# A change to a kernel

A Trainium2 kernel in raw Bass. Each change is traced through the code before it is run; then its result is given, and at the end why.

## The inputs

From the reference program:

~~~python
kernel_name = 'mk_macaron_d1_jaxref_r4_6b8d65'
~~~

The reference program's inputs, by name, type and shape:

~~~text
L0_attn_x: float32 [2, 2048, 256]
L0_attn_wq: float32 [16, 256, 16]
L0_attn_bq: float32 [16, 1, 16]
L0_attn_wk: float32 [16, 256, 16]
L0_attn_bk: float32 [16, 1, 16]
L0_attn_wv: float32 [16, 256, 16]
L0_attn_bv: float32 [16, 1, 16]
L0_attn_wo: float32 [256, 256]
L0_attn_bo: float32 [256]
L0_ffn_k0: bool [512, 1024]
L0_ffn_k1: bool [1024, 1024]
L0_ffn_k2: bool [1024, 256]
L0_ffn_s0: float32 []
L0_ffn_s1: float32 []
L0_ffn_s2: float32 []
~~~

## The kernel

This version passes the check below. Parts that the changes do not touch are left out, as marked.

~~~python
from contextlib import ExitStack
from dataclasses import dataclass, replace
import concourse.bass as bass
from concourse import mybir
F32 = mybir.dt.float32
F16 = mybir.dt.float16
BF16 = mybir.dt.bfloat16
U8 = mybir.dt.uint8
I32 = mybir.dt.int32
ACT = mybir.ActivationFunctionType
ALU = mybir.AluOpType
AX = mybir.AxisListType
P = 128
BANK = 512
EPS = 1e-5
@dataclass
class Step:
    kind: str
    u: int = 0
    m: int = 0
    on_act: bool = True
    lo: int = 0
# ... lines 23 to 31 left out
    mate: object = None
    def last(self):
        return self.hi == self.n
FILLS = {
# ... lines 36 to 47 left out
class Numbers:
    def __init__(self):
        self.mm = self.act = self.dve = self.turn = 0
        self.held = [(0, 0)] * 8
    def lay(self, s, ring):
        n, _, helped, alone = FILLS[s.kind]
        s.lo, s.hi, s.n = 0, n, n
        s.bank = ring[self.turn % len(ring)]
        self.turn += 1
        s.free_act, s.free_dve = self.held[s.bank]
        add_act, add_dve = helped if s.on_act else alone
        self.mm, self.act, self.dve = self.mm + 1, self.act + add_act, self.dve + add_dve
        s.mm, s.act, s.dve, s.hi_dve = self.mm, self.act, self.dve, self.dve - 1
        self.held[s.bank] = (self.act if add_act else 0, self.dve if add_dve else 0)
def build(nc, x, wq, bq, wk, bk, wv, bv, wo_t, bo, k0, k1, k2, s0, s1, s2, out):
    batches, seq, dim = x.shape
    heads = bq.shape[0]
    hd = dim // heads
    hidden = k1.shape[0]
    tokens = batches * seq
    blocks = tokens // BANK
    tpb = BANK // P
    kd = dim // P
    kh = hidden // P
    hpt = P // hd
    va = hd + 1
    key_tiles = seq // P
    qblocks = seq // BANK
    per_bank = BANK // dim
    assert qblocks == 4 and kd == 2 and hd == 16 and heads == 16 and batches == 2
    ACT0_SCALE = 64.0
    ACT1_SCALE = 1.0 / 16.0
    SAFE_SCORE = 60.0
    score_scale = float(hd) ** -0.5
    SAFE_NORMS = 0.98 * SAFE_SCORE * 2.0 / score_scale
    QK_SCALE = 1024.0
    RING = 4
    PROB_SLOTS = 8
    GROUP = 4
    BESIDE = 8.0
    groups = batches * qblocks * heads // GROUP
    group_steps = key_tiles // 2
    att_steps = groups * group_steps
    block_groups = heads // GROUP
    WHOLE = [0, 1, 2, 3, 5, 6, 7]
    SHARED = [5, 6, 7]
    O_BANK = 4
    def qkv(u):
        return [Step("qk", u, 0), Step("qk", u, 1), Step("qk", u, 2), Step("sq", u, 0), Step("qk", u, 3),
                Step("sq", u, 1), Step("v", u, 0), Step("sq", u, 2), Step("v", u, 1), Step("sq", u, 3)]
    def norm_turn(kind, u):
        return [Step("norm", u, kind), Step("xn", u, kind)]
    def turns(kind, u):
        return [Step(kind, u, k) for k in range(kd)]
    def from_attention(u):
        return ([Step("fetch", u, half) for half in range(kd)],
                [Step("heads", u, c) for c in range(kd * tpb)], [Step("out", u, m) for m in range(2)])
    def layers(u, ahead, behind):
        steps, divide, project = [], [], []
        after = behind is not None and behind < blocks
        if after:
            steps += norm_turn(1, behind)
        elif behind == blocks:
            steps.append(Step("peak"))
        if ahead is not None:
            if ahead >= blocks:
                fetch, divide, project = from_attention(ahead)
                steps += fetch
        early = after and behind % qblocks == qblocks - 1
        for m in range(kh):
            if m == 2 and ahead is not None and ahead < blocks:
                steps += norm_turn(0, ahead)
            if early and m == (4 if ahead < blocks else 2):
                steps += turns("turn_at", behind) + qkv(behind)
                if behind == qblocks - 1:
                    steps.append(Step("stage"))
            if project and m == kh - 2:
                steps += project + norm_turn(2, ahead)
            if m == kh - 2:
                if ahead is not None and not project:
                    steps += turns("turn_x", ahead)
                if after and not early:
                    steps += turns("turn_at", behind)
            steps.append(Step("l2", u, m))
            if m in (1, 3):
                steps += divide[2 * m - 2:2 * m + 2]
        if project:
            steps += turns("turn_x", ahead)
        if ahead is not None:
            steps += [Step("l1", ahead, m) for m in range(kh)]
        if after and not early:
            steps += qkv(behind)
        if behind == blocks:
            steps.append(Step("range", blocks - 1))
        return steps + [Step("l3", u, t) for t in range(tpb // per_bank)] + [Step("load", u + RING - 1)]
    side = norm_turn(0, 0) + [Step("w0", 0, 0)] + turns("turn_x", 0) + [Step("w0", 0, 1), Step("w1")]
    side += [Step("l1", 0, m) for m in range(kh)]
    for u in range(2 * blocks):
        side += layers(u, u + 1 if u + 1 < 2 * blocks else None, u - 1 if 0 < u <= blocks + 1 else None)
    side = [s for s in side if s.kind != "load" or s.u < 2 * blocks]
    numbers = Numbers()
    work = []
    find = {}
    def lay(s, ring, on_act):
        s.on_act = on_act
        if s.kind in FILLS:
            numbers.lay(s, ring)
        find[s.kind, s.u, s.m] = s
        work.append(s)
    while not (side[0].kind == "l2" and side[0].u == qblocks + 1):
        lay(side.pop(0), WHOLE, True)
    scores_free = max(numbers.held[b][0] for b in range(4)), max(numbers.held[b][1] for b in range(4))
    def lay_idle(n):
        while side and side[0].kind not in FILLS:
            s = side[0]
            if s.kind == "fetch" and n <= group_steps * (block_groups * (s.u - blocks) + 2 * (s.m + 1)):
                break
            lay(side.pop(0), SHARED, False)
    def lay_pair(slots):
        s, t = side[0], side[1]
        if not s.n:
            for half in (s, t):
                half.on_act = False
                numbers.lay(half, SHARED)
                find[half.kind, half.u, half.m] = half
            s.hi = 0
        lo, s.hi = s.hi, s.hi + slots
        work.append(replace(s, lo=lo, hi=s.hi, n=2 * s.n, mate=t))
        if s.hi < 2 * s.n:
            return False
        s.lo, s.hi = 0, s.n
        work.append(replace(t, lo=t.n, hi=t.n))
        del side[0:2]
        return True
    def paired():
        return side and side[0].kind in ("l1", "l2") and side[0].m % 2 == 0 and side[1].kind == side[0].kind
    def lay_values(n):
        work.append(Step("values", n))
        if (n + 1) % group_steps == 0:
            work.append(Step("o", n // group_steps))
    credit = 0.0
    for n in range(att_steps):
        work.append(Step("att", n))
        work.append(Step("score", n, 0))
        lay_idle(n)
        if paired():
            first = 5 if side[0].kind == "l2" else 4
            lay_pair(first)
            work.append(Step("score", n, 1))
            lay_pair(8 - first)
            work.append(Step("score", n, 2))
            if n:
                lay_values(n - 1)
            credit = 0.0
        else:
            if n:
                lay_values(n - 1)
            work += [Step("score", n, 1), Step("score", n, 2)]
            credit += BESIDE
            while credit > 0 and side and side[0].kind in FILLS and (not paired() or side[0].lo < side[0].hi < side[0].n):
                s = side[0]
                if not s.n:
                    s.on_act = False
                    numbers.lay(s, SHARED)
                    find[s.kind, s.u, s.m] = s
                    s.hi = 0
                cost = FILLS[s.kind][1]
                lo = s.hi
                while s.hi < s.n and credit > 0:
                    s.hi += 1
                    credit -= cost
                work.append(replace(s, lo=lo))
                if s.hi == s.n:
                    s.lo = 0
                    side.pop(0)
                    lay_idle(n)
        if n == group_steps * (groups // 2 - 1):
            assert ("v", blocks - 1, 1) in find
    work.append(Step("values", att_steps - 1))
    work.append(Step("o", groups - 1))
    if side[0].n and side[0].hi < side[0].n or side[0].kind == side[1].kind and side[1].n:
        if side[1].n:
            lay_pair(2 * side[0].n - side[0].hi)
        else:
            s = side.pop(0)
            work.append(replace(s, lo=s.hi, hi=s.n))
            s.lo, s.hi = 0, s.n
    work.append(Step("att_end"))
    tail_at = len(work)
    while side:
        lay(side.pop(0), WHOLE, True)
    done_fast = (numbers.mm, numbers.act, numbers.dve)
    again_a, again_b = len(work), 0
    redo = 2 * blocks
    for i in range(blocks):
        if i + 1 < RING:
            lay(Step("load", redo + i), WHOLE, True)
    for i in range(blocks):
        u = redo + i
        for s in norm_turn(1, u) + turns("turn_at", u) + [Step("gqk", u, n) for n in range(2 * kd)] + [
                Step("v", u, 0), Step("v", u, 1)]:
            lay(s, WHOLE, True)
        lay(Step("load", u + RING - 1), WHOLE, True)
    again_b = len(work)
    done_inputs = (numbers.mm, numbers.act, numbers.dve)
    redo_out = redo + blocks
    for i in range(blocks):
        u = redo_out + i
        fetch, divide, project = from_attention(u)
        for s in fetch + divide + project + norm_turn(2, u) + turns("turn_x", u) + [Step("l1", u, m) for m in range(kh)] + [
                Step("l2", u, m) for m in range(kh)] + [Step("l3", u, t) for t in range(tpb // per_bank)]:
            lay(s, WHOLE, True)
        if u + RING - 1 < redo_out + blocks:
            lay(Step("load", u + RING - 1), WHOLE, True)
    def block_of(u):
        return u % blocks
    pair_no = {mm: no + 1 for no, mm in enumerate(s.mm for s in work if s.mate and s.last())}
    norm_no, turned = {}, []
    for s in work:
        if s.kind == "norm":
            norm_no[s.u, s.m] = len(turned)
            turned.append(find["turn_at" if s.m == 1 else "turn_x", s.u, kd - 1].mm)
    stores, last_norm = {}, {}
    for s in work:
        if s.kind == "l3":
            stores[s.u] = 1
        if s.kind == "norm":
            last_norm[s.u] = norm_no[s.u, s.m]
    def stores_until(u):
        return 32 * sum(stores.get(v, 0) for v in range(u % RING, u + 1, RING))
    with ExitStack() as ctx:
        def sb(name, shape, dt):
            return ctx.enter_context(nc.sbuf_tensor(name, shape, dt))
        def sem(name):
            return ctx.enter_context(nc.semaphore(name))
        pe, dve, act, pool, sp = nc.tensor, nc.vector, nc.scalar, nc.gpsimd, nc.sync
        psum = ctx.enter_context(nc.psum_tensor("psum", [P, 8, BANK], F32))
        x_sb = sb("x_sb", [P, RING, tpb, dim], F32)
        v_sb = sb("v_sb", [P, tokens // P, heads, va], F32)
        w0 = sb("w0", [P, kd, hidden], F16)
        w1 = sb("w1", [P, kh, hidden], F16)
        w2 = sb("w2", [P, kh, dim], F16)
        wq_sb = sb("wq_sb", [P, kd, dim], F32)
        wk_sb = sb("wk_sb", [P, kd, dim], F32)
        wv_sb = sb("wv_sb", [P, kd, dim], F32)
        wo_sb = sb("wo_sb", [P, kd, dim], F32)
# ... lines 294 to 297 left out
        h0_hi = sb("h0_hi", [P, kh, BANK], F16)
        h0_lo = sb("h0_lo", [P, kh, BANK], F16)
# ... lines 300 to 305 left out
        xt_hi = sb("xt_hi", [P, kd, BANK], F16)
        xt_lo = sb("xt_lo", [P, kd, BANK], F16)
        at = sb("at", [P, kd, BANK], F32)
        piece = sb("piece", [P, 2 * kd, 2, BANK], F16)
        square = sb("square", [P, 2, BANK], BF16)
        att_t = sb("att_t", [P, kd, BANK], F32)
# ... lines 312 to 332 left out
        def internal(name, shape, dt):
            return nc.dram_tensor(name, shape, dt, kind="Internal").ap()
# ... lines 335 to 351 left out
        w0_done, w1_act, w1_dve, w2_done, qk_scaled = (
            sem(n) for n in ("w0_done", "w1_act", "w1_dve", "w2_done", "qk_scaled"))
        mm_done, act_done, dve_done = sem("mm_done"), sem("act_done"), sem("dve_done")
        ln, ln_x, squared, peaked, bo_added, halves = (
            sem(n) for n in ("ln", "ln_x", "squared", "peaked", "bo_added", "halves"))
        qk_sem, exp_sem, pv_sem = sem("qk"), sem("exp"), sem("pv")
        o_copied, den_inv, att_ready = sem("o_copied"), sem("den_inv"), sem("att_ready")
# ... lines 359 to 361 left out
        CONSTS = 6
        IDENT = 3
        SCALARS = 10
        WEIGHTS_IN = 16 * 10
        LN_STEPS = 2 * tpb + 14
        STAGE = 16 * 2 * 2 * GROUP
        O_MOVE = 16 * 2 * GROUP
        O_ZEROED = 1
# ... lines 370 to 373 left out
        def wait_hi(engine, s):
            if s.on_act:
                engine.wait_ge(act_done, s.act)
            else:
                engine.wait_ge(dve_done, s.hi_dve)
        def x_loads(u):
            return u // RING + 1 - (u % RING == 0)
        def load_x(u):
            i = block_of(u)
            ts = slice(i * tpb, (i + 1) * tpb)
            sp.dma_start(x_sb[:, u % RING], (x_tiles if u < blocks else x1_tiles)[:, ts, :]).then_inc(x_in[u % RING], 16)
        def act_loads():
            for n, s in enumerate((s0, s1, s2)):
                act.dma_start(scal[:, n:n + 1], s.broadcast_to((P, 1))).then_inc(scal_in, 16)
            for k in range(kd):
                act.dma_start(k0_raw[:, k::kd, :], k0.rearrange("(h k p) n -> p k h n", p=P, k=kd)[:, k]
                              ).then_inc(k0_in[k], 16)
        def sp_loads():
# ... lines 392 to 396 left out
            for dst, src in ((wq_sb, wq), (wk_sb, wk), (wv_sb, wv), (wo_sb, wo_t)):
                sp.dma_start(dst[:], src.rearrange("(k p) n -> p k n", p=P)).then_inc(weights_in, 16)
            for dst, src in ((bq_sb, bq), (bk_sb, bk)):
                for k in range(kd):
# ... lines 401 to 425 left out
        def pool_scalars():
# ... lines 427 to 432 left out
            w1_factor = ACT1_SCALE / ACT0_SCALE
            pool.tensor_scalar(scal[:, 12:13], scal[:, 6:7], 2.0 * ACT0_SCALE, None, ALU.mult).then_inc(scal_done, 1)
            pool.tensor_scalar(scal[:, 13:14], scal[:, 7:8], 2.0 * w1_factor, None, ALU.mult).then_inc(scal_done, 1)
            pool.tensor_scalar(scal[:, 14:15], scal[:, 7:8], -w1_factor, None, ALU.mult).then_inc(scal_done, 1)
            pool.tensor_tensor(scal[:, 9:12], scal[:, 0:3], scal[:, 6:9], ALU.mult).then_inc(scal_done, 1)
            pool.wait_ge(scal_done, 7)
# ... lines 439 to 444 left out
        def dve_w0(m):
            cols = slice(m * hidden // 2, (m + 1) * hidden // 2)
            for k in range(kd):
                dve.wait_ge(k0_in[k], 16)
                dve.tensor_tensor(w0[:, k, cols], k0_raw[:, k, cols], k0_raw[:, kd + k, cols], ALU.subtract
                                  ).then_inc(w0_done, 1)
        def dve_w1():
            dve.wait_ge(k1_in, 16)
            for k in range(1, kh, 2):
                dve.tensor_scalar(w1[:, k, :], k1_raw[:, k, :], scal[:, 13:14], scal[:, 14:15], ALU.mult, ALU.add
                                  ).then_inc(w1_dve, 1)
        def act_w1():
            act.wait_ge(k1_in, 16)
            act.wait_ge(scal_done, SCALARS)
            for k in range(0, kh, 2):
                act.activation(w1[:, k, :], k1_raw[:, k, :], ACT.Identity, scale=scal[:, 13:14], bias=scal[:, 14:15]
                               ).then_inc(w1_act, 1)
        def pe_steps(steps):
            for s in steps:
                if s.kind == "att":
# ... lines 465 to 476 left out
        def pe_fill(s):
# ... lines 478 to 483 left out
            for j in range(s.lo, s.hi):
# ... lines 485 to 490 left out
                elif s.kind == "l1":
                    half, k = divmod(j, kd)
                    if m == 0 and half == 0:
                        wait_hi(pe, find["turn_x", u, k])
                        if u == 0:
                            pe.wait_ge(w0_done, k + 1)
                    if u == 0 and m == kh // 2 and j < kd:
                        pe.wait_ge(w0_done, kd + k + 1)
                    if m == 0 and half == 1:
                        pe.wait_ge(dve_done, find["turn_x", u, k].dve)
                    mm = pe.matmul(psum[:, bank, :], w0[:, k, m * P:(m + 1) * P], (xt_hi, xt_lo)[half][:, k, :],
                                   start=(j == 0), stop=(j == s.n - 1))
                elif s.kind == "l2":
                    half, k = divmod(j, kh)
                    if m == 0 and half == 0:
                        wait_hi(pe, find["l1", u, k])
                        if u == 0 and k % 2 == 0:
                            pe.wait_ge(w1_act, k // 2 + 1)
                        if u == 0 and k % 2 == 1:
                            pe.wait_ge(w1_dve, k // 2 + 1)
                    if m == 0 and half == 1:
                        pe.wait_ge(dve_done, find["l1", u, k].dve)
                    mm = pe.matmul(psum[:, bank, :], w1[:, k, m * P:(m + 1) * P], (h0_hi, h0_lo)[half][:, k, :],
                                   start=(j == 0), stop=(j == s.n - 1))
                elif s.kind == "l3":
                    t, jj = divmod(j, 2 * kh)
                    half, k = divmod(jj, kh)
                    if m == 0 and t == 0 and half == 0:
                        wait_hi(pe, find["l2", u, k])
                        if u == 0:
                            pe.wait_ge(w2_done, 1)
                    if m == 0 and t == 0 and half == 1:
                        pe.wait_ge(dve_done, find["l2", u, k].dve)
                    tile = m * per_bank + t
                    mm = pe.matmul(psum[:, bank, t * dim:(t + 1) * dim], (h1_hi, h1_lo)[half][:, k, tile * P:(tile + 1) * P],
                                   w2[:, k, :], start=(jj == 0), stop=(jj == 2 * kh - 1))
                elif s.kind in ("qk", "gqk"):
                    if m == 0:
# ... lines 529 to 531 left out
                        else:
                            pe.wait_ge(dve_done, turn.dve)
                        pe.wait_ge(qk_scaled, 4)
                    w, half = (wq_sb, wk_sb)[m % 2], m // 2
                    mm = pe.matmul(psum[:, bank, :], w[:, j, half * P:(half + 1) * P], at[:, j, :],
# ... lines 537 to 541 left out
                elif s.kind in ("v", "out"):
                    t, k = divmod(j, kd)
                    tile = m * per_bank + t
                    if s.kind == "out" and j == 0:
                        pe.wait_ge(att_ready, ready_after(u, m))
                    src, w = (at, wv_sb) if s.kind == "v" else (att_t, wo_sb)
                    mm = pe.matmul(psum[:, bank, t * dim:(t + 1) * dim], src[:, k, tile * P:(tile + 1) * P],
                                   w[:, k, :], start=(k == 0), stop=(k == kd - 1))
                elif s.kind == "range":
                    pe.wait_ge(peaked, 3)
                    mm = pe.transpose(psum[0:1, bank, 0:P], flag_f[:, kd:kd + 1], ident[:])
            if s.last():
                mm.then_inc(mm_done, 1)
        def out_no(u):
            return u - blocks if u < redo else u - redo_out + blocks
        def ready_after(u, m):
            return 2 * tpb * out_no(u) + tpb + per_bank * (m + 1)
        def pe_pair(s):
            u, n = s.u, s.mate.n
            if s.lo == 0:
                for bank in (s, s.mate):
                    if bank.free_act:
                        pe.wait_ge(act_done, bank.free_act)
                    if bank.free_dve:
                        pe.wait_ge(dve_done, bank.free_dve)
            for i in range(s.lo, s.hi):
                turned, j = divmod(i, n)
                half, k = divmod(j, n // 2)
                if i == n:
                    pe.wait_ge(halves, 2 * pair_no[s.mm])
                if s.m == 0 and not turned:
                    before = find["turn_x" if s.kind == "l1" else "l1", u, k]
                    if half == 0:
                        wait_hi(pe, before)
                    else:
                        pe.wait_ge(dve_done, before.dve)
                w = (w0 if s.kind == "l1" else w1)[:, k, :]
                a = ((xt_hi, xt_lo) if s.kind == "l1" else (h0_hi, h0_lo))[half][:, k, :]
                for bank, first in ((s, 0), (s.mate, 1)):
                    r = (first + turned) % 2
                    rows = slice(64 * r, 64 * r + 64)
                    mm = pe.matmul(psum[:, bank.bank, :], w[rows, bank.m * P:(bank.m + 1) * P], a[rows, :],
                                   start=(i == 0), stop=(i == 2 * n - 1))
                    if i == n - 1:
                        mm.then_inc(halves, 1)
                    if i == 2 * n - 1:
                        mm.then_inc(mm_done, 1)
        def pe_scores(n, tile, pair):
            g, tp = divmod(n, group_steps)
            t = 2 * tp + tile
            e = 4 * n + 2 * tile + pair
            if e >= 2:
                pe.wait_ge(exp_sem, e - 1)
            slot = g % 2 * 2 + pair
            for r in range(2):
                rows = slice(64 * r, 64 * r + 64)
                mm = pe.matmul(psum[:, 2 * pair + r, :], k_st[rows, slot, t * P:(t + 1) * P], q_st[rows, slot, :],
                               start=True, stop=True)
            mm.then_inc(qk_sem, 1)
        def pe_values(n):
            g, tp = divmod(n, group_steps)
            b, g4 = g // (qblocks * block_groups), g % block_groups
            for tile in range(2):
                t = 2 * tp + tile
                if t == 0:
                    pe.wait_ge(o_copied, O_ZEROED + g)
                    pe.wait_ge(dve_done, find["v", (b + 1) * qblocks - 1, 1].dve)
                for j in range(GROUP):
                    e = 4 * n + 2 * tile + j // 2
# ... lines 611 to 615 left out
        def pe_attention(n):
            if n == 0:
                pe.wait_ge(act_done, scores_free[0])
                pe.wait_ge(dve_done, scores_free[1])
            if n % group_steps == 0:
                g = n // group_steps
                pe.wait_ge(staged[g % 2], STAGE * (g // 2 + 1))
        def act_steps(steps):
            for s in steps:
                u, m, bank = s.u, s.m, s.bank
# ... lines 626 to 631 left out
                elif s.kind == "turn_x":
                    act.wait_ge(mm_done, s.mm)
                    act.activation(xt_hi[:, m, :], psum[:, bank, :], ACT.Copy).then_inc(act_done, 1)
                elif s.kind == "turn_at":
                    act.wait_ge(mm_done, s.mm)
                    act.activation(at[:, m, :], psum[:, bank, :], ACT.Copy).then_inc(act_done, 1)
                elif s.kind in ("l1", "l2"):
                    hi = (h0_hi if s.kind == "l1" else h1_hi)[:, m, :]
                    act.wait_ge(mm_done, s.mm)
                    act.activation(hi, psum[:, bank, :], ACT.Relu).then_inc(act_done, 1)
                elif s.kind == "qk":
                    act.wait_ge(qk_scaled, 4)
                    act.wait_ge(mm_done, s.mm)
                    if u:
# ... lines 646 to 656 left out
        def act_attention(n):
            for tile in range(2):
                for pair in range(2):
                    e = 4 * n + 2 * tile + pair
                    act.wait_ge(qk_sem, e + 1)
                    if e >= PROB_SLOTS:
                        act.wait_ge(pv_sem, (e - PROB_SLOTS) // 2 + 1)
                    act.activation(prob[:, e % PROB_SLOTS], psum[:, 2 * pair:2 * pair + 2, :], ACT.Exp,
                                   scale=score_scale / QK_SCALE ** 2).then_inc(exp_sem, 1)
        def dve_steps(steps):
            for s in steps:
                u, m, bank = s.u, s.m, s.bank
# ... lines 669 to 684 left out
                elif s.kind == "turn_x":
                    if s.on_act:
                        dve.wait_ge(act_done, s.act)
                    else:
                        dve.wait_ge(mm_done, s.mm)
                        dve.tensor_copy(xt_hi[:, m, :], psum[:, bank, :]).then_inc(dve_done, 1)
                        dve.wait_ge(dve_done, s.hi_dve)
                    dve.tensor_tensor(xt_lo[:, m, :], psum[:, bank, :], xt_hi[:, m, :], ALU.subtract).then_inc(dve_done, 1)
                elif s.kind == "turn_at":
                    if not s.on_act:
                        dve.wait_ge(mm_done, s.mm)
                        dve.tensor_copy(at[:, m, :], psum[:, bank, :]).then_inc(dve_done, 1)
                elif s.kind in ("l1", "l2"):
                    hi, lo = (h0_hi, h0_lo) if s.kind == "l1" else (h1_hi, h1_lo)
                    if s.on_act:
                        dve.wait_ge(act_done, s.act)
                    else:
                        dve.wait_ge(mm_done, s.mm)
                        dve.tensor_scalar(hi[:, m, :], psum[:, bank, :], 0.0, None, ALU.max).then_inc(dve_done, 1)
                        dve.wait_ge(dve_done, s.hi_dve)
                    dve.scalar_tensor_tensor(lo[:, m, :], psum[:, bank, :], 0.0, hi[:, m, :], ALU.max, ALU.subtract
# ... lines 706 to 710 left out
                elif s.kind == "qk":
                    bias = (bq_sb, bk_sb)[m % 2][:, m // 2:m // 2 + 1]
                    dve.wait_ge(qk_scaled, 4)
                    if s.on_act:
                        dve.wait_ge(act_done, s.act)
                    else:
                        dve.wait_ge(mm_done, s.mm)
                        dve.wait_ge(piece_out[m], 16 * u)
                        dve.tensor_scalar(piece[:, m, 0, :], psum[:, bank, :], bias, None, ALU.add).then_inc(dve_done, 1)
                        dve.wait_ge(dve_done, s.hi_dve)
                    dve.scalar_tensor_tensor(piece[:, m, 1, :], psum[:, bank, :], bias, piece[:, m, 0, :],
# ... lines 722 to 738 left out
        def dve_norm(s):
            u, n = s.u, norm_no[s.u, s.m]
            m, base = moment[:, n % 2], LN_STEPS * n
            if s.m == 2:
                dve.wait_ge(dve_done, find["out", u, 1].dve)
            elif s.m == 1 and u < blocks:
                dve.wait_ge(dve_done, find["l3", u, 1].dve)
            elif u:
                dve.wait_ge(x_in[u % RING], 16 * x_loads(u))
            for t in range(tpb):
                if u == 0:
                    dve.wait_ge(x0_in[t], 16)
                dve.bn_stats(stats[:, t, :], x_sb[:, u % RING, t, :]).then_inc(ln, 1)
            dve.wait_ge(ln, base + tpb)
            for t in range(tpb):
                dve.bn_aggr(m[:, t, :], stats[:, t, :]).then_inc(ln, 1)
            dve.wait_ge(ln, base + 2 * tpb)
            var, minus_half, square_y, factor = (root[:, k, :] for k in range(4))
            dve.tensor_scalar(var, m[:, :, 1], EPS, None, ALU.add).then_inc(ln, 1)
            dve.wait_ge(ln, base + 2 * tpb + 1)
            dve.tensor_scalar(root_i[:, 0, :], var.bitcast(I32), 1, None, ALU.logical_shift_right).then_inc(ln, 1)
            dve.tensor_scalar(minus_half, var, -0.5, None, ALU.mult).then_inc(ln, 1)
            dve.wait_ge(ln, base + 2 * tpb + 3)
            dve.tensor_scalar(root_i[:, 1, :], root_i[:, 0, :], -1.0, float(0x5f3759df), ALU.mult, ALU.add).then_inc(ln, 1)
            y = root_i[:, 1, :].bitcast(F32)
            for k in range(3):
# ... lines 765 to 776 left out
                to = rstd[:, n % 2, :] if k == 2 else root[:, 4, :] if k == 0 else root_i[:, 0, :].bitcast(F32)
                dve.scalar_tensor_tensor(to, factor, 1.5, y, ALU.add, ALU.mult).then_inc(ln, 1)
                y = to
        def dve_xn(s):
            u, n = s.u, norm_no[s.u, s.m]
            dve.wait_ge(ln, LN_STEPS * (n + 1))
            if n >= 2:
                dve.wait_ge(mm_done, turned[n - 2])
            for t in range(tpb):
                dve.tensor_scalar(xn[:, n % 2, t, :], x_sb[:, u % RING, t, :], moment[:, n % 2, t, 0:1],
                                  rstd[:, n % 2, t:t + 1], ALU.subtract, ALU.mult).then_inc(ln_x, 1)
        def dve_heads(s):
            half, c = divmod(s.m, tpb)
            no = out_no(s.u)
            cols = slice(c * P, (c + 1) * P)
            dve.wait_ge(att_in[half], 16 * 2 * (no + 1))
            dve.reciprocal(den_t[:, half, cols], den_t[:, half, cols]).then_inc(den_inv, 1)
            dve.wait_ge(den_inv, 2 * tpb * no + s.m + 1)
            dve.tensor_tensor(att_t[:, half, cols], att_t[:, half, cols], den_t[:, half, cols], ALU.mult
                              ).then_inc(att_ready, 1)
        def dve_o(g):
            dve.wait_ge(pv_sem, key_tiles * (g + 1))
            if g >= 2:
                dve.wait_ge(o_out[g % 2], O_MOVE * (g // 2))
            dve.tensor_copy(o_sb[:, g % 2, :], psum[:, O_BANK, :]).then_inc(o_copied, 1)
        def dve_peak():
            dve.wait_ge(dve_done, find["sq", blocks - 1, 2 * kd - 1].dve)
            dve.tensor_reduce(peak[:], norms[:], AX.X, ALU.max).then_inc(peaked, 1)
            dve.wait_ge(peaked, 1)
            dve.tensor_tensor(flag_f[:, 0:kd], peak[:, 0, :], peak[:, 1, :], ALU.add).then_inc(peaked, 1)
            dve.wait_ge(peaked, 2)
            dve.reduce_max(flag_f[:, kd:kd + 1], flag_f[:, 0:kd], AX.X).then_inc(peaked, 1)
        def dve_range(s):
            dve.wait_ge(mm_done, s.mm)
            dve.reduce_max(flag_f[0:1, 0:1], psum[0:1, s.bank, 0:P], AX.X).then_inc(dve_done, 1)
            dve.wait_ge(dve_done, s.dve - 2)
            dve.tensor_scalar(flag_f[0:1, 1:2], flag_f[0:1, 0:1], SAFE_NORMS * QK_SCALE ** 2, None, ALU.is_le
                              ).then_inc(dve_done, 1)
            dve.wait_ge(dve_done, s.dve - 1)
            dve.tensor_scalar(flag[:], flag_f[0:1, 1:2], -1.0, 1.0, ALU.mult, ALU.add).then_inc(dve_done, 1)
        def pool_steps(steps):
            for s in steps:
                u, m = s.u, s.m
                if s.kind == "qk" and s.last():
                    wait_hi(pool, s)
                    if 2 * kd * u + m >= 2:
                        v, k = (u, m - 2) if m >= 2 else (u - 1, m + 2)
                        pool.wait_ge(mm_done, find["sq", v, k].mm)
                    pool.tensor_tensor(square[:, m % 2, :], piece[:, m, 0, :], piece[:, m, 0, :], ALU.mult
                                       ).then_inc(squared, 1)
                elif s.kind == "out" and m == 0 and s.lo == 0:
                    pool.wait_ge(x_in[u % RING], 16 * x_loads(u))
                    pool.tensor_tensor(x_sb[:, u % RING], x_sb[:, u % RING],
                                       bo_sb[:].unsqueeze(1).broadcast_to((P, tpb, dim)), ALU.add).then_inc(bo_added, 1)
        def sp_steps(steps):
            for s in steps:
                u, m = s.u, s.m
                if s.kind == "att":
                    if s.u % group_steps == 0:
                        g = s.u // group_steps
                        if g + 1 < groups:
                            sp_stage(g + 1)
                elif s.kind == "o":
                    sp_o(u)
                elif s.kind == "stage":
                    sp_stage(u)
                elif s.kind == "load":
                    sp_load(u)
                elif s.kind == "fetch":
                    sp_fetch(u, m)
                elif s.kind not in FILLS or not s.last():
                    continue
# ... lines 849 to 857 left out
                elif s.kind == "l3":
                    ts = slice(block_of(u) * tpb + m * per_bank, block_of(u) * tpb + (m + 1) * per_bank)
                    sp.wait_ge(dve_done, s.dve)
                    sp.dma_start((x1_tiles if u < blocks else out_tiles)[:, ts, :],
                                 x_sb[:, u % RING, m * per_bank:(m + 1) * per_bank, :]).then_inc(x_out[u % RING], 16)
        def sp_load(u):
            old = u - RING
            if old >= 0:
                if stores_until(old):
                    sp.wait_ge(x_out[old % RING], stores_until(old))
                sp.wait_ge(ln_x, tpb * (last_norm[old] + 1))
            if u >= blocks:
                i = block_of(u)
                sp.wait_ge(x_out[i % RING], stores_until(i))
            load_x(u)
        def sp_stage(g):
# ... lines 874 to 882 left out
            for j in range(GROUP):
                slot, row = g % 2 * 2 + j // 2, 64 * (j % 2)
                hrows = slice((GROUP * g4 + j) * hd, (GROUP * g4 + j + 1) * hd)
                for c in range(2):
                    rows = slice(row + 2 * c * hd, row + 2 * (c + 1) * hd)
                    sp.dma_start(k_st[rows, slot, :], qk_dram[1, c:c + 1, hrows, keys].broadcast_to((2, hd, seq))
                                 ).then_inc(staged[g % 2], 16)
                    sp.dma_start(q_st[rows, slot, :], qk_dram[0, :, hrows, queries]).then_inc(staged[g % 2], 16)
        def sp_o(g):
            qb, g4 = divmod(g, block_groups)
            cols = slice(qb * BANK, (qb + 1) * BANK)
            sp.wait_ge(o_copied, O_ZEROED + g + 1)
            for j in range(GROUP):
                h = GROUP * g4 + j
                sp.dma_start(att_dram[h * hd:(h + 1) * hd, cols], o_sb[32 * j:32 * j + hd, g % 2, :]
                             ).then_inc(o_out[g % 2], 16)
                sp.dma_start(den_dram[h:h + 1, cols], o_sb[32 * j + hd:32 * j + va, g % 2, :]).then_inc(o_out[g % 2], 16)
        def sp_fetch(u, half):
            i, no = block_of(u), out_no(u)
# ... lines 902 to 908 left out
            if no:
                before = find["out", u - 1 if u != redo_out else redo - 1, 1]
                sp.wait_ge(mm_done, before.mm)
            cols = slice(i * BANK, (i + 1) * BANK)
            hs = P // hd
            sp.dma_start(att_t[:, half, :], att_dram[half * P:(half + 1) * P, cols]).then_inc(att_in[half], 16)
            sp.dma_start(den_t[:, half, :], den_dram[half * hs:(half + 1) * hs, cols].unsqueeze(1).broadcast_to(
                (hs, hd, BANK))).then_inc(att_in[half], 16)
# ... lines 917 to 924 left out
        G_IN = 16 * 2
        G_PE = key_tiles + 1 + key_tiles * qblocks
        G_MAX = key_tiles + 1
        def g_piece(m):
            return prob[:, m // 2, m % 2, :]
        def sp_maxima():
            for n, (b, h) in enumerate(all_heads):
# ... lines 932 to 944 left out
                for qb in range(qblocks):
                    cols = slice(b * seq + qb * BANK, b * seq + (qb + 1) * BANK)
                    sp.wait_ge(g_o, n * qblocks + qb + 1)
                    sp.dma_start(att_dram[hrows, cols], go[0:hd, qb % 2, :]).then_inc(g_out[qb % 2], 16)
                    sp.dma_start(den_dram[h:h + 1, cols], go[hd:va, qb % 2, :]).then_inc(g_out[qb % 2], 16)
        def pe_maxima():
            for n, (b, h) in enumerate(all_heads):
# ... lines 952 to 977 left out
        def pe_maxima_values(n, b, h, qb, t):
            e = (n * qblocks + qb) * key_tiles + t
            pe.wait_ge(g_exp, e + 1)
            if t == 0 and n * qblocks + qb >= 2:
                pe.wait_ge(g_o, n * qblocks + qb - 1)
            pe.matmul(psum[0:va, 4 + qb % 2, :], v_sb[:, b * key_tiles + t, h, :], gp[:, e % 4, :],
                      start=(t == 0), stop=(t == key_tiles - 1)).then_inc(g_pv, 1)
        def act_maxima():
            for n in range(len(all_heads)):
                for qb in range(qblocks):
                    for t in range(key_tiles):
                        e = (n * qblocks + qb) * key_tiles + t
                        act.wait_ge(g_pe, G_PE * n + key_tiles + 1 + qb * key_tiles + t + 1)
                        if e >= 4:
                            act.wait_ge(g_pv, e - 3)
                        act.activation(gp[:, e % 4, :], psum[:, t % 2, :], ACT.Exp,
                                       scale=score_scale / QK_SCALE ** 2).then_inc(g_exp, 1)
# ... lines 995 to 1069 left out
def kernel(**inputs):
# ... lines 1071 to 1073 left out
    def features_first(w):
        return np.ascontiguousarray(np.asarray(w).transpose(1, 0, 2)).reshape(w.shape[1], -1)
# ... lines 1076 to 1087 left out
    args = [nc.dram_tensor(n, v.shape, mybir.dt.from_np(v.dtype), kind="ExternalInput").ap()
            for n, v in arrays.items()]
    shape = a["attn_x"].shape
    result = nc.dram_tensor("out_y", shape, F32, kind="ExternalOutput").ap()
# ... lines 1092 to 1095 left out
~~~

## The check

Each version is built for the chip and then run in the instruction-level simulator with its race detector on. The run must end, and the outputs must be finite and agree with the reference within bounds. A version can fail by a data race, a semaphore race, a deadlock, NaN or inf, wrong values, a read of memory that it has not written, or a refusal by the build. The simulator fills memory that was never written with NaN and refuses most reads of bytes that still belong to an earlier tile. The race detector takes semaphore waits and drains, with what follows from them, as order. Queue order serves between TensorE's matmuls and transposes, except in the row-tile case below; on another engine it does not order a compute instruction's write after an earlier compute instruction's read, whatever the distance. It also counts as data races, when nothing orders them, two engines on one PSUM bank and 32-partition quadrant, reads included; two matmuls from different row tiles of one tiling mode into one bank and quadrant; and two Pool instructions in which different Q7 cores both read or both write the same 16 partitions, the cores being counted from each operand's start partition. A wait on an engine's compute instruction covers its earlier compute instructions. Most reads of SBUF or PSUM bytes last written under another tensor's name are refused, padding included.

## Change 1, to the kernel above

~~~diff
--- before.py
+++ after.py
@@ -1,3 +1,4 @@
+import math
 from contextlib import ExitStack
 from dataclasses import dataclass, replace
 import concourse.bass as bass
@@ -84,7 +85,6 @@
     RING = 4
     PROB_SLOTS = 8
     GROUP = 4
-    BESIDE = 8.0
     groups = batches * qblocks * heads // GROUP
     group_steps = key_tiles // 2
     att_steps = groups * group_steps
@@ -92,9 +92,10 @@
     WHOLE = [0, 1, 2, 3, 5, 6, 7]
     SHARED = [5, 6, 7]
     O_BANK = 4
-    def qkv(u):
-        return [Step("qk", u, 0), Step("qk", u, 1), Step("qk", u, 2), Step("sq", u, 0), Step("qk", u, 3),
-                Step("sq", u, 1), Step("v", u, 0), Step("sq", u, 2), Step("v", u, 1), Step("sq", u, 3)]
+    def projections(u):
+        return [Step("qk", u, n) for n in range(2 * kd)] + [Step("v", u, m) for m in range(2)]
+    def squares(u, pair):
+        return [Step("sq", u, 2 * pair), Step("sq", u, 2 * pair + 1)]
     def norm_turn(kind, u):
         return [Step("norm", u, kind), Step("xn", u, kind)]
     def turns(kind, u):
@@ -114,32 +115,38 @@
                 fetch, divide, project = from_attention(ahead)
                 steps += fetch
         early = after and behind % qblocks == qblocks - 1
+        first = 4 if u < blocks else 2
         for m in range(kh):
             if m == 2 and ahead is not None and ahead < blocks:
                 steps += norm_turn(0, ahead)
-            if early and m == (4 if ahead < blocks else 2):
-                steps += turns("turn_at", behind) + qkv(behind)
+            if early and m == first:
+                steps += turns("turn_at", behind)
+            if early and m == first + 2:
+                steps += projections(behind)
                 if behind == qblocks - 1:
                     steps.append(Step("stage"))
             if project and m == kh - 2:
                 steps += project + norm_turn(2, ahead)
-            if m == kh - 2:
-                if ahead is not None and not project:
-                    steps += turns("turn_x", ahead)
-                if after and not early:
-                    steps += turns("turn_at", behind)
             steps.append(Step("l2", u, m))
             if m in (1, 3):
                 steps += divide[2 * m - 2:2 * m + 2]
-        if project:
+        if after and not early:
+            steps += turns("turn_at", behind)
+        if ahead is not None:
             steps += turns("turn_x", ahead)
+        steps.append(Step("l3", u, 0))
+        if after:
+            if not early:
+                steps += projections(behind)
+            steps += squares(behind, 0)
+        if behind == blocks:
+            steps.append(Step("range", blocks - 1))
+        steps.append(Step("l3", u, 1))
+        if after:
+            steps += squares(behind, 1)
         if ahead is not None:
             steps += [Step("l1", ahead, m) for m in range(kh)]
-        if after and not early:
-            steps += qkv(behind)
-        if behind == blocks:
-            steps.append(Step("range", blocks - 1))
-        return steps + [Step("l3", u, t) for t in range(tpb // per_bank)] + [Step("load", u + RING - 1)]
+        return steps + [Step("load", u + RING - 1)]
     side = norm_turn(0, 0) + [Step("w0", 0, 0)] + turns("turn_x", 0) + [Step("w0", 0, 1), Step("w1")]
     side += [Step("l1", 0, m) for m in range(kh)]
     for u in range(2 * blocks):
@@ -157,6 +164,8 @@
     while not (side[0].kind == "l2" and side[0].u == qblocks + 1):
         lay(side.pop(0), WHOLE, True)
     scores_free = max(numbers.held[b][0] for b in range(4)), max(numbers.held[b][1] for b in range(4))
+    PAIRS = {"l1": (4, 4), "l2": (5, 3), "qk": (1, 1), "v": (2, 2), "out": (2, 2)}
+    PART = 10.5
     def lay_idle(n):
         while side and side[0].kind not in FILLS:
             s = side[0]
@@ -166,72 +175,70 @@
     def lay_pair(slots):
         s, t = side[0], side[1]
         if not s.n:
-            for half in (s, t):
-                half.on_act = False
-                numbers.lay(half, SHARED)
-                find[half.kind, half.u, half.m] = half
+            for bank in (s, t):
+                bank.on_act = False
+                numbers.lay(bank, SHARED)
+                find[bank.kind, bank.u, bank.m] = bank
             s.hi = 0
         lo, s.hi = s.hi, s.hi + slots
         work.append(replace(s, lo=lo, hi=s.hi, n=2 * s.n, mate=t))
-        if s.hi < 2 * s.n:
-            return False
-        s.lo, s.hi = 0, s.n
-        work.append(replace(t, lo=t.n, hi=t.n))
-        del side[0:2]
-        return True
-    def paired():
-        return side and side[0].kind in ("l1", "l2") and side[0].m % 2 == 0 and side[1].kind == side[0].kind
-    def lay_values(n):
-        work.append(Step("values", n))
-        if (n + 1) % group_steps == 0:
-            work.append(Step("o", n // group_steps))
-    credit = 0.0
+        if s.hi == 2 * s.n:
+            s.lo, s.hi = 0, s.n
+            work.append(replace(t, lo=t.n, hi=t.n))
+            del side[0:2]
+    def lay_single(passes):
+        while passes > 0 and side and side[0].kind in FILLS and side[0].kind not in PAIRS:
+            s = side[0]
+            if not s.n:
+                s.on_act = False
+                numbers.lay(s, SHARED)
+                find[s.kind, s.u, s.m] = s
+                s.hi = 0
+            lo = s.hi
+            while s.hi < s.n and passes > 0:
+                s.hi += 1
+                passes -= FILLS[s.kind][1]
+            work.append(replace(s, lo=lo))
+            if s.hi == s.n:
+                s.lo = 0
+                side.pop(0)
+                lay_idle(n)
+    def singles():
+        total = 0
+        for s in side:
+            if s.kind in PAIRS or s.kind == "fetch":
+                break
+            if s.kind in FILLS:
+                matmuls, cost, _, _ = FILLS[s.kind]
+                total += cost * (matmuls - s.hi)
+        return total
     for n in range(att_steps):
         work.append(Step("att", n))
         work.append(Step("score", n, 0))
         lay_idle(n)
-        if paired():
-            first = 5 if side[0].kind == "l2" else 4
-            lay_pair(first)
-            work.append(Step("score", n, 1))
-            lay_pair(8 - first)
-            work.append(Step("score", n, 2))
-            if n:
-                lay_values(n - 1)
-            credit = 0.0
+        if side[0].kind in PAIRS:
+            for between, slots in enumerate(PAIRS[side[0].kind]):
+                lay_pair(slots)
+                work.append(Step("score", n, 1 + between))
         else:
-            if n:
-                lay_values(n - 1)
+            total = singles()
+            if total:
+                lay_single(total / math.ceil(total / PART))
             work += [Step("score", n, 1), Step("score", n, 2)]
-            credit += BESIDE
-            while credit > 0 and side and side[0].kind in FILLS and (not paired() or side[0].lo < side[0].hi < side[0].n):
-                s = side[0]
-                if not s.n:
-                    s.on_act = False
-                    numbers.lay(s, SHARED)
-                    find[s.kind, s.u, s.m] = s
-                    s.hi = 0
-                cost = FILLS[s.kind][1]
-                lo = s.hi
-                while s.hi < s.n and credit > 0:
-                    s.hi += 1
-                    credit -= cost
-                work.append(replace(s, lo=lo))
-                if s.hi == s.n:
-                    s.lo = 0
-                    side.pop(0)
-                    lay_idle(n)
+        if n:
+            work.append(Step("values", n - 1))
+            if n % group_steps == 0:
+                work.append(Step("o", n // group_steps - 1))
         if n == group_steps * (groups // 2 - 1):
             assert ("v", blocks - 1, 1) in find
     work.append(Step("values", att_steps - 1))
     work.append(Step("o", groups - 1))
-    if side[0].n and side[0].hi < side[0].n or side[0].kind == side[1].kind and side[1].n:
-        if side[1].n:
-            lay_pair(2 * side[0].n - side[0].hi)
-        else:
-            s = side.pop(0)
-            work.append(replace(s, lo=s.hi, hi=s.n))
-            s.lo, s.hi = 0, s.n
+    if side[0].n and side[1].n:
+        lay_pair(2 * side[0].n - side[0].hi)
+    elif side[0].n:
+        s = side.pop(0)
+        work.append(replace(s, lo=s.hi, hi=s.n))
+        s.lo, s.hi = 0, s.n
     work.append(Step("att_end"))
     tail_at = len(work)
     while side:
@@ -261,7 +268,11 @@
             lay(Step("load", u + RING - 1), WHOLE, True)
     def block_of(u):
         return u % blocks
-    pair_no = {mm: no + 1 for no, mm in enumerate(s.mm for s in work if s.mate and s.last())}
+    changes_before, changes = {}, 0
+    for s in work:
+        if s.mate and s.last():
+            changes_before[s.mm] = changes
+            changes += 4 if s.kind in ("v", "out") else 2
     norm_no, turned = {}, []
     for s in work:
         if s.kind == "norm":
@@ -564,28 +575,46 @@
                         pe.wait_ge(act_done, bank.free_act)
                     if bank.free_dve:
                         pe.wait_ge(dve_done, bank.free_dve)
+            wide = s.kind in ("v", "out")
+            length = kd if wide else n
             for i in range(s.lo, s.hi):
-                turned, j = divmod(i, n)
-                half, k = divmod(j, n // 2)
-                if i == n:
-                    pe.wait_ge(halves, 2 * pair_no[s.mm])
-                if s.m == 0 and not turned:
-                    before = find["turn_x" if s.kind == "l1" else "l1", u, k]
-                    if half == 0:
-                        wait_hi(pe, before)
+                part, turned = (i // (2 * length), i // length % 2) if wide else (0, i // length)
+                j = i % length
+                if turned and j == 0:
+                    pe.wait_ge(halves, changes_before[s.mm] + 2 * (part + 1))
+                term, k = (0, j) if wide or s.kind == "qk" else divmod(j, n // 2)
+                if not turned:
+                    if s.kind in ("l1", "l2") and s.m == 0:
+                        before = find["turn_x" if s.kind == "l1" else "l1", u, k]
+                        if term == 0:
+                            wait_hi(pe, before)
+                        else:
+                            pe.wait_ge(dve_done, before.dve)
+                    elif s.kind == "qk" and s.m == 0:
+                        pe.wait_ge(dve_done, find["turn_at", u, k].dve)
+                        pe.wait_ge(qk_scaled, 4)
+                    elif s.kind == "out" and i == 0:
+                        pe.wait_ge(att_ready, ready_after(u, 1))
+                for bank, first in ((s, 0), (s.mate, 1)):
+                    r, m = (first + turned + part) % 2, bank.m
+                    rows, cols = slice(64 * r, 64 * r + 64), slice(m * P, (m + 1) * P)
+                    to = psum[:, bank.bank, :]
+                    if s.kind == "l1":
+                        w, a = w0[rows, k, cols], (xt_hi, xt_lo)[term][rows, k, :]
+                    elif s.kind == "l2":
+                        w, a = w1[rows, k, cols], (h0_hi, h0_lo)[term][rows, k, :]
+                    elif s.kind == "qk":
+                        w, a = (wq_sb, wk_sb)[m % 2][rows, k, m // 2 * P:(m // 2 + 1) * P], at[rows, k, :]
                     else:
-                        pe.wait_ge(dve_done, before.dve)
-                w = (w0 if s.kind == "l1" else w1)[:, k, :]
-                a = ((xt_hi, xt_lo) if s.kind == "l1" else (h0_hi, h0_lo))[half][:, k, :]
-                for bank, first in ((s, 0), (s.mate, 1)):
-                    r = (first + turned) % 2
-                    rows = slice(64 * r, 64 * r + 64)
-                    mm = pe.matmul(psum[:, bank.bank, :], w[rows, bank.m * P:(bank.m + 1) * P], a[rows, :],
-                                   start=(i == 0), stop=(i == 2 * n - 1))
-                    if i == n - 1:
-                        mm.then_inc(halves, 1)
+                        tile = m * per_bank + part
+                        src, wide_w = (at, wv_sb) if s.kind == "v" else (att_t, wo_sb)
+                        to = psum[:, bank.bank, part * dim:(part + 1) * dim]
+                        w, a = src[rows, k, tile * P:(tile + 1) * P], wide_w[rows, k, :]
+                    mm = pe.matmul(to, w, a, start=(turned == 0 and j == 0), stop=(turned == 1 and j == length - 1))
                     if i == 2 * n - 1:
                         mm.then_inc(mm_done, 1)
+                    elif not turned and j == length - 1:
+                        mm.then_inc(halves, 1)
         def pe_scores(n, tile, pair):
             g, tp = divmod(n, group_steps)
             t = 2 * tp + tile
@@ -824,7 +853,7 @@
                         pool.wait_ge(mm_done, find["sq", v, k].mm)
                     pool.tensor_tensor(square[:, m % 2, :], piece[:, m, 0, :], piece[:, m, 0, :], ALU.mult
                                        ).then_inc(squared, 1)
-                elif s.kind == "out" and m == 0 and s.lo == 0:
+                elif s.kind == "fetch" and m == 0:
                     pool.wait_ge(x_in[u % RING], 16 * x_loads(u))
                     pool.tensor_tensor(x_sb[:, u % RING], x_sb[:, u % RING],
                                        bo_sb[:].unsqueeze(1).broadcast_to((P, tpb, dim)), ALU.add).then_inc(bo_added, 1)
~~~

### Trace

1. Hunks in order.
- `import math`, `BESIDE` removed: host arithmetic only.
- `qkv` becomes `projections` and `squares`: order of `qk`, `v`, `sq`; buffers `at`, `piece`, `square`; semaphores `squared`, `mm_done`.
- `layers`: `turn_at`, `turn_x`, `l3`, `l1`, `range` change place; `xt_*`, `at`, `h0_*`, `h1_*`, `x_sb`.
- `PAIRS`, `PART`, `lay_pair`, `lay_single`, `singles`: `qk`, `v`, `out` are now also row-paired on banks 5, 6, 7; `values` moves behind the single fills.
- Close of the attention part: partly laid fills.
- `changes_before` replaces `pair_no`: targets on `halves`.
- `pe_pair`: new operands `wq_sb`, `wk_sb`, `at`, `wv_sb`, `att_t`, `wo_sb`; new waits.
- `pool_steps`: the `bo` add to `x_sb` hangs on `fetch` instead of `out`.

2. Order of projections and squares. Pool keeps `square[:, m % 2, :]` in two slots. For `qk` m=2 it waits `find["sq", v, k].mm` with v=u, k=0. The order is now qk0..qk3, v0, v1, sq0, sq1, l3(u,1), sq2, sq3, with l3(u,0) ahead of qk0 or, for the early blocks, between v1 and sq0. Does PE need something from Pool that sits behind that wait? sq0 needs only the square of qk0, sq1 that of qk1; Pool issued both before it stopped at qk2. After sq0 completes Pool squares qk2, and sq2 follows on PE. All four squares before the first `sq` are never demanded, so there is no cycle. For m=0 of the next u the wait is sq(u-1,2), one layer back.

3. `piece` reuse. DVE waits `piece_out[m]` at 16*u for the store, but Pool also reads `piece[:, m, 0]`. Next qk(u+1,m) is evacuated after its `mm_done`; on PE that matmul stands behind sq(u,m), which uses the Pool result. For behind=3 (in layers(4)) the squares come in that layer, before the projections of behind=4. The `squared` wait itself is in left-out lines, unaltered by the diff.

4. Moved turns and l3. `xt` is written after turn_x(ahead) `mm_done`; l1(ahead-1) is earlier on PE, and a wait on an engine's compute instruction covers its earlier compute instructions. `h0` is overwritten by l1(ahead), issued after all l2(u). `h1` is read by l3(u,0) and l3(u,1), both before l2(u+1). `at` is rewritten by turn_at(behind), after v(behind-1). l3 m=0 still waits for each l2 hi and lo; m=1 follows on the same queue.

5. Early turns. `first = 4 if u < blocks else 2`, projections at `first + 2`. At u=4 that is m=4 and m=6; kh must exceed 6. k0 is loaded with `kd` slices and l2 uses kh; the old code needed m=4 to be reached. If kh were 6, v(3) would be missing from `find`. A width of 1024 gives kh=8, with `divide` at m 1 and 3 and `project` at m=6. The skill pages give no value; 8 is the plausible one and fits `PAIRS["l2"]` (32 slots, 4 trips of 8).

6. Norm buffers. `xn` waits `turned[n - 2]`. In layers(5): norm1(4)=n, norm0(6)=n+1, then both turns; layers(6) norm1(5)=n+2 waits turn_at(4), laid already. norm1 also waits `find["l3", u, 1].dve`, which comes after the earlier `xn` reads of `moment`, so the write is ordered.

7. Slot arithmetic. l1: n=4, 2n=8, 4+4 finishes in one step. qk: n=2, 2n=4, one slot twice, two steps. v and out: n=4, 2n=8, two steps. Thus the second `lay_pair` in a step is always the one that ends a pair, and `side[0]` cannot change kind in the middle of the loop. `side[1]` is the mate: projections give (qk0,qk1), (qk2,qk3), (v0,v1), and `project` gives (out0,out1).

8. Attention deadline: the assert at n = 8*15 = 120 wants v(7,1) laid. Layers 5 and 6 take about 16 (l2) + 2..3 + 6 + 2..3 + 4 = 30..32 steps each, layers(7) two more for `out`. Layers(8) lays l2 0..1 (4), turn_at (1), l2 2..3 (4), qk (4), then v: near n=106 to 112. FILLS costs are left out, so this is an estimate; it stays under 120. The stage for group 16 is reached by SP at att 120, behind the qk stores.

9. `singles` and `lay_single`. The free name `n` is the loop variable of `build`; each call happens inside the loop. `total / math.ceil(total / PART)` is only computed if total is nonzero. Rounding may put one slot in the next step; `hi` records it. A blocked `fetch` breaks `singles` at once and fills stop. fetch(15,1) requires n > 256, so `side` never runs empty. At the end a partial pair has `side[1].n` set, a partial single does not: both branches fit.

10. `values` after singles. PE at step n runs fills and scores, then values(n-1). Exp of e=4n+3 needs `pv_sem` 2n-2, which is values through n-2, issued one step earlier. This is the order that the paired branch already used; `o` for group n//8-1 follows values(n-1), and values of the next group's first tile come at the next step.

11. `pe_pair` for v, by hand. length=2, n=4. i=0,1: part 0, turned 0, s on rows 0-63, mate on 64-127; `halves` rises by 2 at i=1. i=2: wait changes_before+2, rows swap. i=4,5: part 1, turned 0, r=(first+0+1)%2, so s stays on rows 64-127 as at i=2,3: no change of row tile in a bank there. At i=5 `halves` is +4; i=6 waits +4 and swaps. i=7 increments `mm_done` twice. `changes += 4` for v and out, 2 for the rest, agrees. Is a wait met by a later increment? No later matmul is issued until the wait passes.

12. Does a second `start` in the same bank hurt? Part 1 starts after part 0's last matmul; the Trainium skill's PSUM page says the flag clears bits, not data, and part 0 no longer accumulates. Within a part the turned half has start False and adds onto set bits.

13. Waits of the new pairs. qk m=0 waits `turn_at(u,k).dve`: turn_at for behind>=4 is laid in the attention part with on_act False, so DVE wrote `at`. qk_scaled 4 is kept. out waits `ready_after(u, 1)` = 8*no+8, every head column, a stricter target than before; all eight `heads` come before m=6. Both banks' free waits run at s.lo==0. fp32 operands of 64 rows start at 0 or 64 on both sides; the tensor engine page gives these positions as legal.

14. Pool's add. fetch(u,0) waits `x_in` for load(u), laid at the end of layers(u-3), two layers earlier. The load itself waits stores and `ln_x` of u-4, so nobody else uses the slot. Could Pool stall earlier squares? Squares of earlier blocks precede fetch, and load(9) needs norm1(5) in layers(6) only. In the redo part load(24..26) precede their fetches, load(27) the fourth. Order of adds equals order of outs, so `bo_added` counts hold; out's DVE wait on it is in left-out lines.

15. Mate entries with lo=hi=n and no matmul go through left-out lines of `pe_steps`; those lines served l1 and l2 in that form already, and whether they test kinds is not visible.

16. Weighing. No fault was reached. The riskiest new access is the two-part row-paired v/out group in one bank; `r, m = (first + turned + part) % 2, bank.m` together with the `halves` targets closes it. Remaining doubt: kh, the unprinted FILLS and the dispatch lines. The forecast is that the version passes.

Verdict before the run: it passes the check (chance of passing: 77 in 100).

### Result

The version passed the check. It also gave the right result on a Trainium2 chip.

## Why change 1 passed

A near version deadlocked:

~~~text
DeadlockException: Deadlock detected!
simulate(): machine quiescent with 41 timeline(s) still parked — deadlock:
  core 0 I-14400: parked on SemWait { wait: SyncWait { sync_type: semaphore, id: 146, ant_name: Some("qk"), wait_mode: sem_ge_imm, wait_value: Some(467), wait_reg: None }, receive_overhead_ns: 4 }
  core 0 I-17653: parked on SemWait { wait: SyncWait { sync_type: semaphore, id: 144, ant_name: Some("bo_added"), wait_mode: sem_ge_imm, wait_value: Some(2), wait_reg: None }, receive_overhead_ns: 11 }
[cut]
~~~

From that version to this one:

~~~diff
--- before.py
+++ after.py
@@ -854,5 +854,5 @@
                     pool.tensor_tensor(square[:, m % 2, :], piece[:, m, 0, :], piece[:, m, 0, :], ALU.mult
                                        ).then_inc(squared, 1)
-                elif s.kind == "out" and m == 0 and s.lo == 0:
+                elif s.kind == "fetch" and m == 0:
                     pool.wait_ge(x_in[u % RING], 16 * x_loads(u))
                     pool.tensor_tensor(x_sb[:, u % RING], x_sb[:, u % RING],
~~~

The weak point is Pool's in-order stream. The square of qk m=2 waits `find["sq", v, k].mm`, and the change moves the first `sq` of a block behind `l3` m=0. In layers(8) the order is fetch(9), then projections(7) at m=4, then out(9) at m=kh-2, then turn_x(9), l3(8,0) and only then sq(7,0).

DVE's evacuation of out(9) needs the second `bo_added`. With the near version's `s.kind == "out"`, that add stands in Pool's stream behind the square of qk(7,2). Pool then waits for sq(7,0) on PE; PE must first issue turn_x(9), which needs norm 2 of block 9, and `dve_norm` waits for out(9)'s `dve_done`. That closes a cycle.

The message fits. One engine, likely DVE (the wait is in left-out lines), is parked on `bo_added` at 2. The `qk` wait for 467 is `e + 1` with e = 466, so ACT at n = 116: PE had stopped issuing scores, as a consequence.

`elif s.kind == "fetch" and m == 0:` puts the add before projections(7). It then waits only for the load of its slot. The deciding rule, that an engine meets its waits in issue order, is consistent with the message, whose printed part does not show Pool's own wait.

The trace in hindsight. The forecast was right, but the trace never traced the risk that decides the case. Step 2 asked whether PE needs something behind Pool's wait and looked at squares alone; `bo_added` for out(9) was not followed. Step 14 holds a false line: "Squares of earlier blocks precede fetch". The squares of block 7's qk follow fetch(9), and those of block 6 follow fetch(8); for block 7 that placement is what prevents the cycle. Step 14 took the stall in one direction only: the add delaying squares, not squares delaying the add.

Steps 5 and 8 rested on a guessed kh and unseen FILLS costs, step 15 on left-out dispatch lines. The run settles these doubts, the assert at n = 120 included.

To carry over. When matmuls that release one waiting instruction are moved later, list every other instruction behind it on that in-order engine, and check that none is needed by work now placed before those matmuls.
